# A change to a kernel

A Trainium2 kernel in raw Bass. Each change is traced through the code before it is run; then its result is given, and at the end why.

## The inputs

The reference program's inputs, by name, type and shape:

~~~text
x: float32 [6250, 256]
src: int32 [206250]
dst: int32 [206250]
edge_attr_3: float32 [206250, 3]
L0_gnn_W: float32 [256, 256]
L0_gnn_a_src: float32 [8, 32]
L0_gnn_a_dst: float32 [8, 32]
L0_gnn_edge_W: float32 [256, 3]
L0_gnn_edge_b: float32 [256]
L0_gnn_bias: float32 [256]
L0_mix_Wqkv: float32 [768, 256]
L0_mix_bqkv: float32 [768]
L0_mix_Wproj: float32 [256, 256]
L0_mix_bproj: float32 [256]
L0_mix_temperature: float32 [1, 8, 1, 1]
L0_ffn_Wr: float32 [256, 8]
L0_ffn_br: float32 [8]
L0_ffn_W1: float32 [8, 256, 256]
L0_ffn_b1: float32 [8, 256]
L0_ffn_g1: float32 [8, 256]
L0_ffn_be1: float32 [8, 256]
L0_ffn_m1: float32 [8, 256]
L0_ffn_v1: float32 [8, 256]
L0_ffn_W2: float32 [8, 256, 256]
L0_ffn_b2: float32 [8, 256]
L0_ffn_g2: float32 [8, 256]
L0_ffn_be2: float32 [8, 256]
L0_ffn_m2: float32 [8, 256]
L0_ffn_v2: float32 [8, 256]
L0_ffn_Wo: float32 [8, 256, 256]
L0_ffn_bo: float32 [8, 256]
~~~

## The kernel

This version passes the check below. Parts that the changes do not touch are left out, as marked.

~~~python
import numpy as np
import concourse.bass as bass
import concourse.mybir as mybir
from contextlib import ExitStack
F32 = mybir.dt.float32
BF16 = mybir.dt.bfloat16
I32 = mybir.dt.int32
ALU = mybir.AluOpType
ACT = mybir.ActivationFunctionType
AX = mybir.AxisListType.X
P = 128
C = 256
H = 8
HD = C // H
EXPERTS = 8
LN_EPS = 1e-5
NORM_EPS = 1e-12
BN_EPS = 1e-3
# ... lines 19 to 25 left out
VE = HD + 1
SRC_W = H * VE
# ... lines 28 to 31 left out
TG = 2
GE = TG * P
WN = P // 2
# ... lines 35 to 38 left out
def wait(eng, sem, value):
    if not (isinstance(value, int) and value <= 0):
        eng.wait_ge(sem, value)
def ready(eng, sem, k, u, inc=1):
    wait(eng, sem[u], inc * (k + 1))
def freed(eng, sem, k, u, inc=1):
    wait(eng, sem[u], inc * k)
def before(eng, sem, k, u, inc=1):
# ... lines 47 to 60 left out
def skewed(eng, n, ahead, body):
    def two(k):
        ahead(2 * k + 1, k, 1)
        body(2 * k, k, 0)
        ahead(2 * k + 2, k + 1, 0)
        body(2 * k + 1, k, 1)
    ahead(0, 0, 0)
    half = (n - 1) // 2
    turns(eng, half, two)
    if n % 2 == 0:
        ahead(n - 1, half, 1)
        body(n - 2, half, 0)
        body(n - 1, half, 1)
    else:
        body(n - 1, half, 0)
# ... lines 76 to 101 left out
def staggered(eng, n, ring, lead, ahead, body):
    def turn(k, end=ring):
        for u in range(ring):
            if u + lead < end:
                ahead(k * ring + u + lead, k + (u + lead) // ring, (u + lead) % ring)
            body(k * ring + u, k, u)
# ... lines 108 to 114 left out
class Kit:
    def __init__(self, nc, stack, tag=""):
        self.nc, self.stack, self.tag, self.sems = nc, stack, tag, []
    def sb(self, name, shape, dt=F32):
        return self.stack.enter_context(self.nc.sbuf_tensor(self.tag + name, shape, dt))
    def ps(self, name, shape, dt=F32):
        return self.stack.enter_context(self.nc.psum_tensor(self.tag + name, shape, dt))
    def sem(self, name):
        self.sems.append(self.nc.alloc_semaphore(self.tag + name))
        return self.sems[-1]
# ... lines 125 to 127 left out
    def sem2(self, name, slots=2):
        return [self.sem(f"{name}_{u}") for u in range(slots)]
def row(d, i):
    return d[bass.ds(i, 1)]
def stage_constants(nc, dims, ins, keep):
    NT, N = dims["NT"], dims["N"]
    with ExitStack() as st:
# ... lines 135 to 137 left out
        stats = s.sb("stats", [P, NT, 6])
        t0 = s.sb("t0", [P, NT])
        t1 = s.sb("t1", [P, NT])
        mean = s.sb("mean", [P, NT])
        var = s.sb("var", [P, NT])
# ... lines 143 to 145 left out
        ps_b = s.ps("ps_b", [1, C])
# ... lines 147 to 150 left out
        NX = 7
        XB = NT // NX
        x_in = [s.sem(f"x_in{b}") for b in range(NX)]
        w_in = s.sem("w_in")
# ... lines 155 to 158 left out
        stats_made = s.sem("stats_made")
        step = s.sem("step")
        var_made = s.sem("var_made")
        std_made = s.sem("std_made")
# ... lines 163 to 203 left out
                def link(ins_):
                    n[0] += 1
                    ins_.then_inc(step, 1)
                    dve.wait_ge(step, n[0])
# ... lines 208 to 240 left out
                link(nc.vector.scalar_tensor_tensor(out=keep["nmr"][:], in0=mean[:], scalar=-1.0, in1=keep["rstd"][:],
                                                    op0=ALU.mult, op1=ALU.mult))
        s.free()
def stage_heads(nc, dims, ins, keep, scr):
    NT = dims["NT"]
    R = 4
    V, A, PE = nc.vector, nc.scalar, nc.tensor
    with ExitStack() as st:
        s = Kit(nc, st, "h_")
        xn = s.sb("xn", [P, R, C])
# ... lines 251 to 254 left out
        ps_t = [s.ps(f"ps_t{u}", [P, 2, P]) for u in range(R)]
        ps_h = [s.ps(f"ps_h{u}", [P, 512]) for u in range(R)]
        xn_made = s.sem("xn_made")
# ... lines 258 to 268 left out
        with nc.Block() as block:
            @block.vector
            def _(dve):
                V.memset(keep["ones3"][:], 1.0)
                def normalise(i):
                    wait(dve, xt_done, i - R + 1)
                    V.tensor_scalar(xn[:, i % R, :], keep["x_all"][:, i, :], keep["rstd"][:, i:i + 1], keep["nmr"][:, i:i + 1],
                                    ALU.mult, ALU.add).then_inc(xn_made, 1)
# ... lines 277 to 297 left out
            def _(act):
                def put(i):
                    act.wait_ge(xt_done, i + 1)
                    A.copy(keep["xnT"][:, :, i * P:(i + 1) * P], ps_t[i % R][:]).then_inc(xnT_made, 1)
# ... lines 302 to 318 left out
            def _(pe):
                def turn(i):
                    pe.wait_ge(xn_made, i + 1)
                    wait(pe, xnT_made, i - R + 1)
                    for c in range(2):
                        last = PE.transpose(ps_t[i % R][:, c, :], xn[:, i % R, c * P:(c + 1) * P], keep["ident"][:])
                    last.then_inc(xt_done, 1)
# ... lines 326 to 354 left out
def stage_kv(nc, dims, ins, keep, scr):
    NT, N = dims["NT"], dims["N"]
    V, A, PE = nc.vector, nc.scalar, nc.tensor
    RF, TD = 4, 2 * TG
    NA = dims["NA"]
    RL, GL = HD + 1 + HD, HD + 1
    HH = H // 2
    with ExitStack() as st:
# ... lines 363 to 370 left out
        zeros = s.sb("zeros", [P, 512])
# ... lines 372 to 378 left out
        ps_g = [s.ps(f"ps_g{c}", [P, 512]) for c in range(2)]
# ... lines 380 to 382 left out
        ps_t = s.ps("ps_t", [P, 2, P])
# ... lines 384 to 409 left out
        with nc.Block() as block:
# ... lines 411 to 465 left out
            def _(pe):
# ... lines 467 to 480 left out
                def turn(i):
                    pe.wait_ge(q_made, i + 1)
                    wait(pe, qT_made, i)
                    for c in range(2):
                        last = PE.transpose(ps_t[:, c, :], qs[:, i % 2, c * P:(c + 1) * P], keep["ident"][:])
                    last.then_inc(qt_done, 1)
# ... lines 487 to 535 left out
            def _(dve):
                V.memset(kp[:, :, :, KO - 1:KO], 1.0)
                V.memset(zeros[:], 0.0).then_inc(set_up, 1)
                V.tensor_scalar(nhalf[:], keep["ident"][:], -0.5, None, ALU.mult).then_inc(half_made, 1)
# ... lines 540 to 549 left out
                def invert(i):
                    u = i % 2
                    dve.wait_ge(f_raw, i + 1)
                    V.reciprocal(fac[:, u, :], fac[:, u, :]).then_inc(fac_made, 1)
                    if i == NT - 1:
                        dve.wait_ge(fac_made, NT)
                        V.tensor_scalar(fac[:, u, :], fac[:, u, :], keep["in_range"][:, 0:1], None, ALU.mult).then_inc(masked, 1)
# ... lines 557 to 641 left out
def stage_mix(nc, dims, ins, keep, scr):
    NT, N, NP, NA = dims["NT"], dims["N"], dims["NP"], dims["NA"]
    SB = 7
    NS = NT // SB
    W = SB * P // 2
# ... lines 647 to 650 left out
    V, A, PE = nc.vector, nc.scalar, nc.tensor
    qT = keep["qT"]
    with ExitStack() as st:
# ... lines 654 to 657 left out
        pq = s.sb("pq", [P, W])
# ... lines 659 to 667 left out
        ps_n = [s.ps(f"ps_n{u}", [P, 512]) for u in range(2)]
# ... lines 669 to 699 left out
        with nc.Block() as block:
# ... lines 701 to 797 left out
            def _(dve):
                def quadratic(u):
# ... lines 800 to 813 left out
                    V.reciprocal(den[:], den[:]).then_inc(den_inv, 1)
                def invert(u):
                    dve.wait_ge(den_inv, u + 1)
                    wait(dve, rd_made, u)
                    V.tensor_copy(rows_d[:], den[:].unsqueeze(2).to_broadcast([P, M, HD])).then_inc(rows_made, 1)
                    dve.wait_ge(rows_made, u + 1)
                    wait(dve, yn_made, u - 1)
                    V.transpose(rd[:, u % 2, :], rows_d[:].rearrange("p m i -> p (m i)")).then_inc(rd_made, 1)
                def divide(u):
                    hb, c = u // 2, u % 2
                    dve.wait_ge(weighed, 4 * u + 4)
                    dve.wait_ge(rd_made, u + 1)
                    wait(dve, o_done, SB * (hb // 2 - 1))
                    V.scalar_tensor_tensor(out=ynT[:, hb // 2 % 2, c, hb % 2 * W:(hb % 2 + 1) * W], in0=ps_n[u % 2][:, 0:W], scalar=keep["v0"][:, c:c + 1],
                                           in1=rd[:, u % 2, :], op0=ALU.add, op1=ALU.mult).then_inc(yn_made, 1)
                def residual(i):
                    sb, t = i // SB, i % SB
                    dve.wait_ge(o_done, i + 1)
                    dve.wait_ge(x_in[sb % 2], 16 * (sb // 2 + 1))
                    V.tensor_tensor(xr[:, sb % 2, t, :], ps_o[:, 0:C], xr[:, sb % 2, t, :], ALU.add).then_inc(res_made, 1)
# ... lines 834 to 847 left out
    NT = -(-N // P)
# ... lines 849 to 855 left out
def lay_out(a):
    a = {n: np.asarray(v) for n, v in a.items()}
    N, E = a["x"].shape[0], a["src"].shape[0]
    d = plan_dims(N, E)
    NT, T = d["NT"], d["T"]
# ... lines 861 to 898 left out
    o["temp"] = a["L0_mix_temperature"].reshape(H)
    dst = np.full(T * GE, 1 << 20, np.int32)
    dst[:E] = a["dst"]
    src = np.zeros(T * GE, np.int32)
    src[:E] = a["src"]
    prev = np.full(T * GE, -1, np.int32)
    prev[1:] = dst[:-1]
    o["dst_rows"] = np.concatenate([prev.reshape(T, GE)[:, :1], dst.reshape(T, GE)], axis=1)
    o["group_last"] = np.ascontiguousarray(dst.reshape(T, GE)[:, GE - 1:])
    o["src_rows"] = src.reshape(T, GE)
    ea = np.zeros((T * GE, EF), np.float32)
    ea[:E] = a["edge_attr_3"]
    o["edge_f"] = np.ascontiguousarray(ea.reshape(T, GE, EF).transpose(0, 2, 1)).reshape(T, EF * GE)
    o["w_edge"] = np.concatenate([a["L0_gnn_edge_W"].T, a["L0_gnn_edge_b"][None]], axis=0)
    for n in ("W1", "W2", "Wo"):
        o[n] = np.ascontiguousarray(a["L0_ffn_" + n].reshape(EXPERTS, 2, P, C).transpose(2, 0, 1, 3))
    for n in ("b1", "g1", "be1", "m1", "v1", "b2", "g2", "be2", "m2", "v2"):
# ... lines 916 to 925 stand in the diff
    TB = -(-T // P)
    SB = 8
    SP = S // SB
    SH = S // 2
    PW = 3 * GE + 2
    FX = EF * GE
    KS = 2 * KW
    with ExitStack() as st:
# ... lines 934 to 967 left out
        f_in = s.sem2("f_in", SB)
# ... lines 969 to 974 left out
        ps_t = [s.ps(f"ps_t{u}", [P, TG, P]) for u in range(2)]
        l_in = s.sem("l_in")
        iotas = s.sem("iotas")
        step = s.sem("step")
# ... lines 979 to 995 left out
        put = s.sem("put")
        stored = s.sem("stored")
        with nc.Block() as block:
            @block.sync
            def _(sp):
# ... lines 1001 to 1004 left out
                sp.dma_start(scr["turns"][:, 0:KS].unsqueeze(0), trow_i[:].rearrange("p (w k) -> p w k", k=KS)).then_inc(stored, 16)
                sp.dma_start(scr["turns"][:, KS:2 * KS].unsqueeze(0), jrow_i[:].rearrange("p (w k) -> p w k", k=KS)).then_inc(stored, 16)
# ... lines 1007 to 1018 left out
                sp.wait_ge(put, 2 * SB)
# ... lines 1020 to 1068 left out
                        last = nc.tensor.transpose(ps_t[b % 2][:, t, 0:SP], x, keep["ident"][0:SP, 0:SP])
# ... lines 1070 to 1073 left out
                def link(ins_):
                    n[0] += 1
                    ins_.then_inc(step, 1)
                    dve.wait_ge(step, n[0])
# ... lines 1078 to 1145 left out
def backwards(v, lo, hi):
    step, n = v.ap[1]
    return bass.AP(v.tensor, v.offset + (hi - 1) * step, [v.ap[0], [-step, hi - lo]])
def stage_edges(nc, dims, ins, keep, scr):
    D, NW, NJ, T = dims["D"], dims["NW"], dims["NJ"], dims["T"]
    KS = 2 * KW
# ... lines 1152 to 1154 left out
    R = 15
    RL = 3
    RP = 2
    V, A, PE = nc.vector, nc.scalar, nc.tensor
    sums = keep["sums"]
    with ExitStack() as st:
# ... lines 1161 to 1208 left out
        ps_p, ps_g = ps_x[:, 0:GE], ps_x[:, GE + 4 * KS:GE + 4 * KS + H]
        ps_end, ps_c = ps_x[0:H, GE:GE + 2 * KS], ps_x[:, GE + 2 * KS:GE + 4 * KS]
        c_in = s.sem("c_in")
        w_in = s.sem("w_in")
# ... lines 1213 to 1253 left out
        shifted = s.sem("shifted")
# ... lines 1255 to 1271 left out
        with nc.Block() as block:
# ... lines 1273 to 1470 left out
            def _(dve):
# ... lines 1472 to 1512 left out
                def back(w):
                    dve.wait_ge(run_made, w + 1)
                    V.tensor_tensor_scan(backwards(seg[:], 0, GE), backwards(pen_w[:, w % 2, :], 1, GE + 1), backwards(run_f[:], 0, GE), NEG, ALU.add, ALU.max).then_inc(seg_made, 1)
# ... lines 1516 to 1520 left out
                def chain_runs(w):
# ... lines 1522 to 1525 left out
                    V.tensor_tensor_scan(runs[:, u, 1:2 * KS + 1], chain_w[:, u, 0, :], ps_end, runs[:, u, 0:1], ALU.add, ALU.max).then_inc(chained, 1)
                def carry_on(w):
                    u = w % 2
                    dve.wait_ge(chained, w + 1)
                    V.tensor_tensor(carry[:], runs[:, u, 0:2 * KS], chain_w[:, u, 1, :], ALU.add).then_inc(carry_made, 1)
                    V.tensor_copy(runs[:, 1 - u, 0:1], runs[:, u, KS:KS + 1]).then_inc(kept, 1)
                def fall(w):
                    dve.wait_ge(carry_made, w + 1)
                    V.tensor_scalar(gap[:], carry[:, 0:1], runs[:, w % 2, 2 * KS:2 * KS + 1], 0.0, ALU.subtract, ALU.min).then_inc(gap_made, 1)
# ... lines 1535 to 1537 left out
                def pick_sum(w):
                    dve.wait_ge(picked_made, w + 1)
                    V.reduce_sum(cfb[:], picked[:], AX).then_inc(cfb_made, 1)
                def lead(w):
                    dve.wait_ge(cfb_made, w + 1)
                    V.scalar_tensor_tensor(out=seg[:], in0=pen_w[:, w % 2, GE + 1:2 * GE + 1], scalar=cfb[:, 0:1], in1=seg[:], op0=ALU.add, op1=ALU.max).then_inc(led_made, 1)
                def shift(w):
                    dve.wait_ge(led_made, w + 1)
                    V.scalar_tensor_tensor(out=seg[:], in0=pen_w[:, w % 2, 2 * GE + 1:3 * GE + 1], scalar=cfb[:, 1:2], in1=seg[:], op0=ALU.add, op1=ALU.max).then_inc(tops_made, 1)
                    dve.wait_ge(tops_made, w + 1)
                    V.tensor_tensor(sc[:], sc[:], seg[:], ALU.subtract).then_inc(shifted, 1)
                def rescale(w, j):
                    dve.wait_ge(a_made, w + 1)
                    V.tensor_scalar(fac[:], ps_g, first[:, w % 2, 0:1], first[:, w % 2, 1:2], ALU.mult, ALU.add).then_inc(fac_made, 1)
# ... lines 1552 to 1554 left out
                    V.tensor_tensor(y, y, fac[:].unsqueeze(2).to_broadcast([P, H, VE]), ALU.mult).then_inc(scaled, 1)
                def add(d, sub):
# ... lines 1557 to 1565 left out
                    V.tensor_tensor(y, ps_a[:, sub, 0:SRC_W], y, ALU.add).then_inc(added, 1)
                def weigh(d):
# ... lines 1568 to 1570 left out
                    V.tensor_tensor(v, v, a_w[:, w % 2, k].unsqueeze(3).to_broadcast([P, TD, H, HD]), ALU.mult).then_inc(weighed, 1)
                spreader(0)
                NZ = -(-NJ // LAG)
                for tau in range(D + LAG + 1):
# ... lines 1575 to 1579 left out
                    if tau < LAG:
                        V.memset(sums[:, tau * NZ:min(NJ, (tau + 1) * NZ), :], 0.0).then_inc(cleared, 1)
# ... lines 1582 to 1602 left out
                    elif chain == 1:
                        fall(w - 1)
                    elif chain == 2:
                        lead(w - 1)
                    if tau >= LAG + 1:
                        add(tau - LAG - 1, 1)
                    if chain == 0:
                        both_ends(w - 1)
                    elif chain == 2:
                        shift(w - 1)
                    elif chain == 3:
                        weigh(tau - LAG)
        s.free()
def stage_combine(nc, dims, ins, keep, scr):
# ... lines 1617 to 1691 stand in the diff
                def link(ins_):
                    n[0] += 1
                    ins_.then_inc(step, 1)
                    dve.wait_ge(step, n[0])
                def invert(i):
                    u = i % R
                    dve.wait_ge(banded[u], i // R + 1)
                    V.tensor_scalar(den[:, i % 2], ps_n[u][:, 0:SRC_W].rearrange("p (h e) -> p h e", e=VE)[:, :, 0], DEN_MIN, None, ALU.max).then_inc(den_made, 1)
                def divide(i):
                    u = i % R
                    dve.wait_ge(den_made, i + 1)
                    V.reciprocal(inv[:, i % 2], den[:, i % 2]).then_inc(inv_made, 1)
# ... lines 1704 to 1819 stand in the diff
    SB = 7
    NS = NT // SB
    W = SB * P // 2
# ... lines 1823 to 1856 stand in the diff
                turns(sp, NS, body)
# ... lines 1858 to 1898 stand in the diff
                        for q in range(4):
                            m, hf = q // 2, q % 2
                            act.wait_ge(l1_done[q], turn + 1)
                            wait(act, l2_done[3], turn)
                            nc.scalar.activation(h1[:, m, hf * W:(hf + 1) * W], ps[q][:, 0:W], ACT.Relu,
                                                 scale=scale["1"][:, e, m:m + 1], bias=shift["1"][:, e, m:m + 1]).then_inc(h1_made[q], 1)
                        for q in range(4):
                            m, hf = q // 2, q % 2
                            act.wait_ge(l2_done[q], turn + 1)
                            wait(act, o_done[3], turn)
                            nc.scalar.activation(h2[:, m, hf * W:(hf + 1) * W], ps[q][:, 0:W], ACT.Relu,
                                                 scale=scale["2"][:, e, m:m + 1], bias=shift["2"][:, e, m:m + 1]).then_inc(h2_made[q], 1)
                turns(act, NS, body)
            @block.tensor
            def _(pe):
# ... lines 1914 to 1920 stand in the diff
                            for c in range(2):
                                last = nc.tensor.matmul(ps[q][:, 0:W], w["W1"][:, e, c, m * P:(m + 1) * P],
                                                        keep["xT"][:, c, bass.ds(i * 2 * W + hf * W, W)],
                                                        start=(c == 0), stop=(c == 1))
                            last.then_inc(l1_done[q], 1)
                        for q in range(4):
                            m, hf = q // 2, q % 2
                            pe.wait_ge(h1_made[hf], turn + 1)
                            pe.wait_ge(h1_made[2 + hf], turn + 1)
                            pe.wait_ge(h1_made[q], turn + 1)
                            for c in range(2):
                                last = nc.tensor.matmul(ps[q][:, 0:W], w["W2"][:, e, c, m * P:(m + 1) * P],
                                                        h1[:, c, hf * W:(hf + 1) * W], start=(c == 0), stop=(c == 1))
                            last.then_inc(l2_done[q], 1)
                        for b in range(SB):
                            q, r = b // 2, b % 2
                            if b in (0, SB // 2):
                                for m in range(2):
                                    pe.wait_ge(h2_made[2 * m + (b > 0)], turn + 1)
                            if r == 0:
                                wait(pe, o_added[q], turn * (2 if q < 3 else 1))
                            for c in range(2):
                                last = nc.tensor.matmul(ps_o[q][:, r, :], h2[:, c, b * P:(b + 1) * P], w["Wo"][:, e, c, :],
                                                        start=(c == 0), stop=(c == 1))
# ... lines 1945 to 1948 left out
def build(nc, dims, ins, out):
    NT, S = dims["NT"], dims["S"]
    def dram(name, shape, dt=F32):
        return nc.dram_tensor("scratch_" + name, shape, dt, kind="Internal").ap()
    NJ, NW, KS = dims["NJ"], dims["NW"], 2 * KW
    scr = dict(
        src_rows=dram("src_rows", (NT, P, SRC_W)), dst_parts=dram("dst_parts", (NJ, 2, WN, HALF), BF16),
        x_mix=dram("x_mix", (NT, P, C)),
# ... lines 1957 to 1962 left out
    with ExitStack() as whole:
        kit = Kit(nc, whole, "k_")
        keep = dict(ident=kit.sb("ident", [P, P]), iota_row=kit.sb("iota_row", [P, P]), iota_p=kit.sb("iota_p", [P, 1]))
        with ExitStack() as part:
            kit = Kit(nc, part, "kn_")
            keep.update(
                x_all=kit.sb("x_all", [P, NT, C]), w_proj=kit.sb("w_proj", [P, 2, C]), ones3=kit.sb("ones3", [3, P], BF16),
                b_rows=kit.sb("b_rows", [3, 3 * C], BF16), gq=kit.sb("gq", [P, 2, 4, P]), own_blk=kit.sb("own_blk", [P, 2, P]), lin_blk=kit.sb("lin_blk", [P, 2, P]),
                den_blk=kit.sb("den_blk", [P, 2, P]), ls=kit.sb("ls", [P, 2]), v0=kit.sb("v0", [P, 2]))
            keep["qT"] = keep["x_all"][:].rearrange("p t c -> p (t c)").rearrange("p (c n) -> p c n", c=2)
            with ExitStack() as nodes:
                kit = Kit(nc, nodes, "kq_")
                keep.update(
                    w_h=kit.sb("w_h", [P, 2, SRC_W]), w_qkv=kit.sb("w_qkv", [P, 2, 3 * C]), b_parts=kit.sb("b_parts", [1, 3, 3 * C], BF16),
                    c_out=kit.sb("c_out", [P, 2 * H]), in_range=kit.sb("in_range", [P, 1]),
                    rstd=kit.sb("rstd", [P, NT]), nmr=kit.sb("nmr", [P, NT]))
                stage_constants(nc, dims, ins, keep)
                stage_plan(nc, dims, ins, keep, scr)
                keep["xnT"] = kit.sb("xnT", [P, 2, NT * P])
                stage_heads(nc, dims, ins, keep, scr)
                stage_kv(nc, dims, ins, keep, scr)
            stage_mix(nc, dims, ins, keep, scr)
        with ExitStack() as part:
            kit = Kit(nc, part, "ke_")
            keep["sums"] = kit.sb("sums", [P, NJ, SRC_W])
# ... lines 1988 to 1997 stand in the diff
    import numpy as np
    import concourse.bacc as bacc
    from concourse.bass_utils import run_bass_kernel_spmd
    arrays, dims = lay_out(inputs)
    nc = bacc.Bacc("TRN2", target_bir_lowering=False, num_devices=1)
    ins = {n: nc.dram_tensor("in_" + n, a.shape, mybir.dt.from_np(a.dtype), kind="ExternalInput").ap() for n, a in arrays.items()}
    out = nc.dram_tensor("out_rows", (dims["NT"] * P, C), F32, kind="ExternalOutput").ap()
    build(nc, dims, ins, out.rearrange("(t p) c -> p t c", p=P))
    r = run_bass_kernel_spmd(nc, [{"in_" + n: np.ascontiguousarray(a) for n, a in arrays.items()}], core_ids=[0])
    return r.results[0]["out_rows"][:dims["N"]]
~~~

## The check

Each version is built for the chip and then run in the instruction-level simulator with its race detector on. The run must end, and the outputs must be finite and agree with the reference within bounds. A version can fail by a data race, a semaphore race, a deadlock, NaN or inf, wrong values, a read of memory that it has not written, or a refusal by the build. The simulator fills memory that was never written with NaN and refuses most reads of bytes that still belong to an earlier tile.

## Change 1, to the kernel above

~~~diff
--- before.py
+++ after.py
@@ -916,10 +916,7 @@
         o[n] = cols(a["L0_ffn_" + n])
     o["Wr"] = halves(a["L0_ffn_Wr"])
     o["br"] = a["L0_ffn_br"]
-    bo = np.zeros((P // EXPERTS, EXPERTS, P // EXPERTS, C), np.float32)
-    for b in range(P // EXPERTS):
-        bo[b, :, b, :] = a["L0_ffn_bo"]
-    o["bo_blocks"] = bo.reshape(P, P // EXPERTS, C)
+    o["bo"] = a["L0_ffn_bo"]
     return o, d
 def stage_plan(nc, dims, ins, keep, scr):
     T, S, NJ, NW = dims["T"], dims["S"], dims["NJ"], dims["NW"]
@@ -1617,75 +1614,78 @@
     NT = dims["NT"]
     SB = 7
     NG = NT // SB
-    BB = P // EXPERTS
-    NB = -(-NT // BB)
     R = 3
-    V = nc.vector
-    sums = keep["sums"]
-    x1, gate = keep["y_all"], keep["gate"]
+    LATE = 2 * SB + R + 2
+    V, A, PE = nc.vector, nc.scalar, nc.tensor
+    sums, norm = keep["sums"], keep["norm"]
+    x1, gate, xT = keep["y_all"], keep["gate"], keep["xT"]
     with ExitStack() as st:
         s = Kit(nc, st, "b_")
         band_sum = s.sb("band_sum", [P, WN])
         wr = s.sb("wr", [P, 2, EXPERTS])
         br = s.sb("br", [P, EXPERTS])
-        bo = s.sb("bo", [P, BB, C])
-        xm = s.sb("xm", [P, 2, SB, C])
+        agg = s.sb("agg", [P, 2, C])
         den = s.sb("den", [P, 2, H])
         inv = s.sb("inv", [P, 2, H])
         stats = s.sb("stats", [P, NT, 6])
-        t0 = s.sb("t0", [P, NT])
-        t1 = s.sb("t1", [P, NT])
-        mean = s.sb("mean", [P, NT])
+        total = s.sb("total", [P, NT])
+        apart = s.sb("apart", [P, NT])
+        var = s.sb("var", [P, NT])
         rstd = s.sb("rstd", [P, NT])
         nmr = s.sb("nmr", [P, NT])
-        xn = s.sb("xn", [P, 2, C])
-        xT = s.sb("xT", [P, 2, 2, P])
-        lg = s.sb("lg", [P, NT, EXPERTS])
-        gateT = s.sb("gateT", [P, NB, P])
+        top = s.sb("top", [P, NT])
+        lg = agg[:].rearrange("p u c -> p (u c)")[:, 0:NT * EXPERTS].rearrange("p (t e) -> p t e", e=EXPERTS)
         ps_n = [s.ps(f"ps_n{u}", [P, 512]) for u in range(R)]
         ps_t = [s.ps(f"ps_t{u}", [P, 2, P]) for u in range(2)]
-        ps_g = s.ps("ps_g", [P, NB, P])
-        ps_b = [s.ps(f"ps_b{u}", [P, 2, C]) for u in range(2)]
-        ps_l = [ps_n[u][:, 0:EXPERTS] for u in range(2)]
+        ps_l = s.ps("ps_l", [P, NT, EXPERTS])
         w_in = s.sem("w_in")
         band_in = s.sem("band_in")
-        xm_in = s.sem2("xm_in")
+        norm_in = s.sem("norm_in")
+        experts_in = s.sem("experts_in")
+        xm_in = [s.sem(f"xm_in{g}") for g in range(NG)]
         banded = s.sem2("banded", R)
         den_made = s.sem("den_made")
         inv_made = s.sem("inv_made")
         divided = s.sem2("divided", R)
-        div_made = s.sem("div_made")
         x1_made = s.sem("x1_made")
-        step = s.sem("step")
         stats_made = s.sem("stats_made")
+        total_made = s.sem("total_made")
+        apart_made = s.sem("apart_made")
+        within_made = s.sem("within_made")
+        between_made = s.sem("between_made")
         var_made = s.sem("var_made")
         std_made = s.sem("std_made")
+        rstd_made = s.sem("rstd_made")
         norm_made = s.sem("norm_made")
-        xn_made = s.sem2("xn_made")
-        turned_x = s.sem2("turned_x")
-        xT_made = s.sem2("xT_made")
-        xT_kept = s.sem2("xT_kept")
-        logits_done = s.sem2("logits_done")
-        lg_made = s.sem2("lg_made")
+        xn_made = s.sem("xn_made")
+        turned_x = s.sem("turned_x")
+        xT_made = s.sem("xT_made")
+        logits_done = s.sem("logits_done")
+        step = s.sem("step")
         shifted = s.sem("shifted")
         exps = s.sem("exps")
-        gate_made = s.sem("gate_made")
-        gate_turned = s.sem("gate_turned")
-        gateT_made = s.sem("gateT_made")
-        bias_done = s.sem2("bias_done")
-        bias_added = s.sem2("bias_added")
-        NP = -(-NT // 2)
+        veps_made = s.sem("veps_made")
+        vstd_made = s.sem("vstd_made")
+        def batch(g):
+            return slice(SB * g, SB * (g + 1))
         with nc.Block() as block:
             @block.sync
             def _(sp):
                 sp.dma_start(band_sum[:], ins["band_sum"]).then_inc(band_in, 16)
                 for g in range(NG):
-                    wait(sp, x1_made, SB * (g - 1))
-                    sp.dma_start(xm[:, g % 2], scr["x_mix"][g * SB:(g + 1) * SB].rearrange("g p w -> p g w")).then_inc(xm_in[g % 2], 16)
-                    if g == 0:
+                    sp.dma_start(x1[:, batch(g), :], scr["x_mix"][batch(g)].rearrange("g p w -> p g w")).then_inc(xm_in[g], 16)
+                    if g == 1:
                         sp.dma_start(wr[:], ins["Wr"]).then_inc(w_in, 16)
                         sp.dma_start(br[:], ins["br"].partition_broadcast(P)).then_inc(w_in, 16)
-                        sp.dma_start(bo[:], ins["bo_blocks"]).then_inc(w_in, 16)
+                        for n in ("b1", "g1", "be1", "m1", "v1", "b2", "g2", "be2", "m2", "v2"):
+                            sp.dma_start(norm[n][:], ins[n]).then_inc(norm_in, 16)
+                for u in range(R):
+                    sp.wait_ge(banded[u], len(range(u, NT, R)))
+                for e in range(EXPERTS):
+                    for m, n in enumerate(("W1", "W2", "Wo")):
+                        sp.dma_start(keep["weights"][:, m, e], ins[n][:, e]).then_inc(experts_in, 16)
+                sp.dma_start(keep["bo"].rearrange("p e c -> p (e c)"), ins["bo"].rearrange("e c -> (e c)").partition_broadcast(P)).then_inc(experts_in, 16)
+                sp.wait_ge(experts_in, 16 * (3 * EXPERTS + 1))
             @block.vector
             def _(dve):
                 n = [0]
@@ -1704,116 +1704,147 @@
                     if i > 0:
                         residual(i - 1)
                     dve.wait_ge(inv_made, i + 1)
-                    V.tensor_tensor(x1[:, i, :].rearrange("p (h d) -> p h d", d=HD),
+                    wait(dve, x1_made, i - 1)
+                    V.tensor_tensor(agg[:, i % 2, :].rearrange("p (h d) -> p h d", d=HD),
                                     ps_n[u][:, 0:SRC_W].rearrange("p (h e) -> p h e", e=VE)[:, :, 1:VE],
                                     inv[:, i % 2].unsqueeze(2).to_broadcast([P, H, HD]), ALU.mult).then_inc(divided[u], 1)
                 def residual(i):
                     g = i // SB
                     if i % SB == 0:
-                        dve.wait_ge(xm_in[g % 2], 16 * (g // 2 + 1))
+                        dve.wait_ge(xm_in[g], 16)
                     dve.wait_ge(divided[i % R], i // R + 1)
-                    V.tensor_tensor(x1[:, i, :], x1[:, i, :], xm[:, g % 2, i % SB, :], ALU.add).then_inc(x1_made, 1)
+                    V.tensor_tensor(x1[:, i, :], agg[:, i % 2, :], x1[:, i, :], ALU.add).then_inc(x1_made, 1)
                 def measure(i):
                     dve.wait_ge(x1_made, i + 1)
                     V.bn_stats(stats[:, i, :], x1[:, i, :]).then_inc(stats_made, 1)
-                for i in range(NT):
-                    invert(i)
-                    if i > 1:
+                def add_means(g):
+                    b = batch(g)
+                    dve.wait_ge(stats_made, SB * (g + 1))
+                    V.tensor_tensor(apart[:, b], stats[:, b, 1], stats[:, b, 4], ALU.subtract).then_inc(apart_made, 1)
+                    V.tensor_tensor(total[:, b], stats[:, b, 1], stats[:, b, 4], ALU.add).then_inc(total_made, 1)
+                def within(g):
+                    b = batch(g)
+                    V.scalar_tensor_tensor(out=var[:, b], in0=stats[:, b, 2], scalar=C * LN_EPS, in1=stats[:, b, 5], op0=ALU.add, op1=ALU.add).then_inc(within_made, 1)
+                def between(g):
+                    b = batch(g)
+                    dve.wait_ge(apart_made, g + 1)
+                    V.scalar_tensor_tensor(out=apart[:, b], in0=apart[:, b], scalar=0.25, in1=apart[:, b], op0=ALU.mult, op1=ALU.mult).then_inc(between_made, 1)
+                def variance(g):
+                    b = batch(g)
+                    dve.wait_ge(within_made, g + 1)
+                    dve.wait_ge(between_made, g + 1)
+                    V.scalar_tensor_tensor(out=var[:, b], in0=var[:, b], scalar=1.0 / C, in1=apart[:, b], op0=ALU.mult, op1=ALU.add).then_inc(var_made, 1)
+                def inverse(g):
+                    b = batch(g)
+                    dve.wait_ge(std_made, g + 1)
+                    V.reciprocal(rstd[:, b], var[:, b]).then_inc(rstd_made, 1)
+                def offset(g):
+                    b = batch(g)
+                    dve.wait_ge(rstd_made, g + 1)
+                    dve.wait_ge(total_made, g + 1)
+                    V.scalar_tensor_tensor(out=nmr[:, b], in0=total[:, b], scalar=-0.5, in1=rstd[:, b], op0=ALU.mult, op1=ALU.mult).then_inc(norm_made, 1)
+                for i in range(NT + 2):
+                    if i < NT:
+                        invert(i)
+                    j, g = (i - 2) % SB, (i - 2) // SB - 1
+                    if i >= 2:
                         measure(i - 2)
-                    divide(i)
-                residual(NT - 1)
-                measure(NT - 2)
-                measure(NT - 1)
-                dve.wait_ge(stats_made, NT)
-                link(V.tensor_tensor(t0[:], stats[:, :, 1], stats[:, :, 4], ALU.add))
-                link(V.tensor_scalar(mean[:], t0[:], 0.5, None, ALU.mult))
-                link(V.tensor_tensor(t0[:], stats[:, :, 1], stats[:, :, 4], ALU.subtract))
-                link(V.tensor_tensor(t0[:], t0[:], t0[:], ALU.mult))
-                link(V.tensor_scalar(t0[:], t0[:], 0.25, LN_EPS, ALU.mult, ALU.add))
-                link(V.tensor_tensor(t1[:], stats[:, :, 2], stats[:, :, 5], ALU.add))
-                V.scalar_tensor_tensor(out=t1[:], in0=t1[:], scalar=1.0 / C, in1=t0[:], op0=ALU.mult, op1=ALU.add).then_inc(var_made, 1)
-                dve.wait_ge(std_made, 1)
-                link(V.reciprocal(rstd[:], t1[:]))
-                V.scalar_tensor_tensor(out=nmr[:], in0=mean[:], scalar=-1.0, in1=rstd[:], op0=ALU.mult, op1=ALU.mult).then_inc(norm_made, 1)
-                dve.wait_ge(w_in, 48)
-                def keep_turned(i, k, u):
-                    ready(dve, xT_made, k, u)
-                    V.tensor_copy(keep["xT"][:, :, bass.ds(i * P, P)], xT[:, u]).then_inc(xT_kept[u], 1)
-                def logits(i, k, u):
-                    ready(dve, logits_done, k, u)
-                    V.tensor_tensor(lg[:, bass.ds(i, 1), :], ps_l[u].unsqueeze(1), br[:].unsqueeze(1), ALU.add).then_inc(lg_made[u], 1)
-                skewed(dve, NT, keep_turned, logits)
-                ready(dve, lg_made, NT // 2, 0)
-                link(V.reduce_max(t0[:], lg[:], AX))
-                V.tensor_tensor(lg[:], lg[:], t0[:].unsqueeze(2).to_broadcast([P, NT, EXPERTS]), ALU.subtract).then_inc(shifted, 1)
+                    if g >= 0:
+                        if j == 0:
+                            add_means(g)
+                        elif j == 1:
+                            within(g)
+                        elif j == 2:
+                            variance(g)
+                        elif j == 4:
+                            inverse(g)
+                    if i < NT:
+                        divide(i)
+                    elif i == NT:
+                        residual(NT - 1)
+                    if g >= 0:
+                        if j == 1:
+                            between(g)
+                        elif j == 5:
+                            offset(g)
+                g = NG - 1
+                add_means(g)
+                within(g)
+                between(g)
+                variance(g)
+                inverse(g)
+                offset(g)
+                dve.wait_ge(norm_in, 160)
+                for q in "12":
+                    V.tensor_scalar(norm["v" + q][:], norm["v" + q][:], BN_EPS, None, ALU.add).then_inc(veps_made, 1)
+                for q in "12":
+                    link(V.tensor_tensor(norm["b" + q][:], norm["b" + q][:], norm["m" + q][:], ALU.subtract))
+                for m, q in enumerate("12"):
+                    dve.wait_ge(vstd_made, m + 1)
+                    link(V.reciprocal(norm["v" + q][:], norm["v" + q][:]))
+                    link(V.tensor_tensor(norm["g" + q][:], norm["g" + q][:], norm["v" + q][:], ALU.mult))
+                    link(V.tensor_tensor(norm["b" + q][:], norm["b" + q][:], norm["g" + q][:], ALU.mult))
+                    link(V.tensor_tensor(norm["b" + q][:], norm["b" + q][:], norm["be" + q][:], ALU.add))
+                dve.wait_ge(w_in, 32)
+                dve.wait_ge(logits_done, NT)
+                dve.wait_ge(x1_made, NT)
+                link(V.tensor_tensor(lg, ps_l[:], br[:].unsqueeze(1).to_broadcast([P, NT, EXPERTS]), ALU.add))
+                link(V.reduce_max(top[:], lg, AX))
+                V.tensor_tensor(lg, lg, top[:].unsqueeze(2).to_broadcast([P, NT, EXPERTS]), ALU.subtract).then_inc(shifted, 1)
                 dve.wait_ge(exps, 1)
-                link(V.reduce_sum(t0[:], lg[:], AX))
-                link(V.reciprocal(t0[:], t0[:]))
-                V.tensor_tensor(gate[:], lg[:], t0[:].unsqueeze(2).to_broadcast([P, NT, EXPERTS]), ALU.mult).then_inc(gate_made, 1)
-                for n_ in range(NP):
-                    k, u = n_ // 2, n_ % 2
-                    b = min(2, NT - 2 * n_)
-                    ready(dve, bias_done, k, u)
-                    v = x1[:, 2 * n_:2 * n_ + b, :]
-                    V.tensor_tensor(v, ps_b[u][:, 0:b, :], v, ALU.add).then_inc(bias_added[u], 1)
+                link(V.reduce_sum(top[:], lg, AX))
+                link(V.reciprocal(top[:], top[:]))
+                link(V.tensor_tensor(gate[:], lg, top[:].unsqueeze(2).to_broadcast([P, NT, EXPERTS]), ALU.mult))
             @block.scalar
             def _(act):
-                act.wait_ge(var_made, 1)
-                nc.scalar.activation(t1[:], t1[:], ACT.Sqrt).then_inc(std_made, 1)
-                act.wait_ge(norm_made, 1)
-                def normalise(i, k, u):
-                    freed(act, turned_x, k, u)
-                    nc.scalar.activation(xn[:, u, :], x1[:, bass.ds(i, 1), :].rearrange("p o c -> p (o c)"), ACT.Identity,
-                                         scale=rstd[:, bass.ds(i, 1)], bias=nmr[:, bass.ds(i, 1)]).then_inc(xn_made[u], 1)
-                def put(i, k, u):
-                    ready(act, turned_x, k, u)
-                    freed(act, logits_done, k, u)
-                    freed(act, xT_kept, k, u)
-                    nc.scalar.copy(xT[:, u], ps_t[u][:]).then_inc(xT_made[u], 1)
-                skewed(act, NT, normalise, put)
+                def normalise(i):
+                    A.activation(xT[:, :, i * P:(i + 1) * P], x1[:, i, :].rearrange("p (c n) -> p c n", c=2), ACT.Identity, scale=rstd[:, i:i + 1], bias=nmr[:, i:i + 1]).then_inc(xn_made, 1)
+                def put(i):
+                    act.wait_ge(turned_x, i + 1)
+                    A.copy(xT[:, :, i * P:(i + 1) * P], ps_t[i % 2][:]).then_inc(xT_made, 1)
+                def root(g):
+                    act.wait_ge(var_made, g + 1)
+                    A.activation(var[:, batch(g)], var[:, batch(g)], ACT.Sqrt).then_inc(std_made, 1)
+                root(0)
+                for g in range(NG):
+                    act.wait_ge(norm_made, g + 1)
+                    for i in range(SB * g, SB * (g + 1)):
+                        normalise(i)
+                    if g + 1 < NG:
+                        root(g + 1)
+                    for i in range(SB * g, SB * (g + 1)):
+                        put(i)
+                for m, q in enumerate("12"):
+                    act.wait_ge(veps_made, m + 1)
+                    A.activation(norm["v" + q][:], norm["v" + q][:], ACT.Sqrt).then_inc(vstd_made, 1)
                 act.wait_ge(shifted, 1)
-                nc.scalar.activation(lg[:], lg[:], ACT.Exp).then_inc(exps, 1)
-                act.wait_ge(gate_turned, 1)
-                for b in range(NB):
-                    m = min(P, NT * EXPERTS - b * P)
-                    nc.scalar.copy(gateT[0:m, b, :], ps_g[0:m, b, :]).then_inc(gateT_made, 1)
+                A.activation(lg, lg, ACT.Exp).then_inc(exps, 1)
             @block.tensor
             def _(pe):
+                def turn(i):
+                    pe.wait_ge(xn_made, i + 1)
+                    wait(pe, xT_made, i - 1)
+                    for c in range(2):
+                        last = PE.transpose(ps_t[i % 2][:, c, :], xT[:, c, i * P:(i + 1) * P], keep["ident"][:])
+                    last.then_inc(turned_x, 1)
+                def logits(i):
+                    pe.wait_ge(xT_made, i + 1)
+                    for c in range(2):
+                        last = PE.matmul(ps_l[:, i, :], xT[:, c, i * P:(i + 1) * P], wr[:, c, :], start=(c == 0), stop=(c == 1))
+                    last.then_inc(logits_done, 1)
                 pe.wait_ge(band_in, 16)
-                for i in range(NT):
-                    u = i % R
-                    wait(pe, divided[u], i // R)
-                    for b in range(2):
-                        last = nc.tensor.matmul(ps_n[u][b * WN:(b + 1) * WN, 0:SRC_W], band_sum[:], sums[:, 2 * i + b, :], start=True, stop=True)
-                    last.then_inc(banded[u], 1)
-                pe.wait_ge(w_in, 48)
-                def turn(i, k, u):
-                    ready(pe, xn_made, k, u)
-                    freed(pe, xT_made, k, u)
-                    for c in range(2):
-                        last = nc.tensor.transpose(ps_t[u][:, c, :], xn[:, u, c * P:(c + 1) * P], keep["ident"][:])
-                    last.then_inc(turned_x[u], 1)
-                def logits(i, k, u):
-                    ready(pe, xT_made, k, u)
-                    freed(pe, lg_made, k, u)
-                    for c in range(2):
-                        last = nc.tensor.matmul(ps_l[u], xT[:, u, c, :], wr[:, c, :], start=(c == 0), stop=(c == 1))
-                    last.then_inc(logits_done[u], 1)
-                skewed(pe, NT, turn, logits)
-                pe.wait_ge(gate_made, 1)
-                flat = gate[:].rearrange("p j e -> p (j e)")
-                for b in range(NB):
-                    m = min(P, NT * EXPERTS - b * P)
-                    last = nc.tensor.transpose(ps_g[0:m, b, :], flat[:, b * P:b * P + m], keep["ident"][:])
-                last.then_inc(gate_turned, 1)
-                pe.wait_ge(gateT_made, NB)
-                for n in range(NP):
-                    k, u = n // 2, n % 2
-                    freed(pe, bias_added, k, u)
-                    for i in range(2 * n, min(NT, 2 * n + 2)):
-                        m = min(P, NT * EXPERTS - i // BB * P)
-                        last = nc.tensor.matmul(ps_b[u][:, i % 2, :], gateT[0:m, i // BB, :], bo[0:m, i % BB, :], start=True, stop=True)
-                    last.then_inc(bias_done[u], 1)
+                pe.wait_ge(w_in, 32)
+                for i in range(NT + LATE + 2):
+                    if i < NT:
+                        u = i % R
+                        wait(pe, divided[u], i // R)
+                        for b in range(2):
+                            last = PE.matmul(ps_n[u][b * WN:(b + 1) * WN, 0:SRC_W], band_sum[:], sums[:, 2 * i + b, :], start=True, stop=True)
+                        last.then_inc(banded[u], 1)
+                    if 0 <= i - LATE < NT:
+                        turn(i - LATE)
+                    if 0 <= i - LATE - 1 < NT:
+                        logits(i - LATE - 1)
         s.free()
 def stage_experts(nc, dims, ins, keep, scr, out):
     NT = dims["NT"]
@@ -1823,34 +1854,21 @@
     with ExitStack() as st:
         s = Kit(nc, st, "e_")
         w = {n: keep["weights"][:, m] for m, n in enumerate(("W1", "W2", "Wo"))}
-        norm = {n: s.sb(n, [P, EXPERTS, 2]) for n in ("b1", "g1", "be1", "m1", "v1", "b2", "g2", "be2", "m2", "v2")}
-        scale = {n: s.sb(f"scale{n}", [P, EXPERTS, 2]) for n in "12"}
-        shift = {n: s.sb(f"shift{n}", [P, EXPERTS, 2]) for n in "12"}
-        h1 = s.sb("h1", [P, 2, 2 * W])
-        h2 = s.sb("h2", [P, 2, 2 * W])
+        scale, shift = {n: keep["norm"]["g" + n] for n in "12"}, {n: keep["norm"]["b" + n] for n in "12"}
+        h1, h2 = (keep["spare"][:, m * 4 * W:(m + 1) * 4 * W].rearrange("p (c n) -> p c n", c=2) for m in range(2))
         ps = [s.ps(f"ps{b}", [P, 512]) for b in range(4)]
         ps_o = [s.ps(f"ps_o{b}", [P, 2, C]) for b in range(4)]
-        norm_in = s.sem("norm_in")
-        w_in = [s.sem(f"w_in{e}") for e in range(EXPERTS)]
-        step = s.sem("step")
-        veps_made = s.sem("veps_made")
-        std_made = s.sem("std_made")
-        norm_made = s.sem("norm_made")
         l1_done = [s.sem(f"l1_done{q}") for q in range(4)]
         h1_made = [s.sem(f"h1_made{q}") for q in range(4)]
         l2_done = [s.sem(f"l2_done{q}") for q in range(4)]
         h2_made = [s.sem(f"h2_made{q}") for q in range(4)]
         o_done = [s.sem(f"o_done{b}") for b in range(4)]
+        b_added = [s.sem(f"b_added{b}") for b in range(4)]
         o_added = [s.sem(f"o_added{b}") for b in range(4)]
         out_stored = s.sem("out_stored")
         with nc.Block() as block:
             @block.sync
             def _(sp):
-                for n in norm:
-                    sp.dma_start(norm[n][:], ins[n]).then_inc(norm_in, 16)
-                for e in range(EXPERTS):
-                    for n in w:
-                        sp.dma_start(w[n][:, e], ins[n][:, e]).then_inc(w_in[e], 16)
                 def body(i):
                     sp.wait_ge(o_added[3], EXPERTS * (i + 1))
                     sp.dma_start(out[:, bass.ds(i * SB, SB), :], keep["y_all"][:, bass.ds(i * SB, SB), :]).then_inc(out_stored, 16)
@@ -1858,41 +1876,27 @@
                 sp.wait_ge(out_stored, 16 * NS)
             @block.vector
             def _(dve):
-                n = [0]
-                def link(ins_):
-                    n[0] += 1
-                    ins_.then_inc(step, 1)
-                    dve.wait_ge(step, n[0])
-                dve.wait_ge(norm_in, 160)
                 V = nc.vector
-                for q in "12":
-                    V.tensor_scalar(norm["v" + q][:], norm["v" + q][:], BN_EPS, None, ALU.add).then_inc(veps_made, 1)
-                for m, q in enumerate("12"):
-                    dve.wait_ge(std_made, m + 1)
-                    link(V.reciprocal(norm["v" + q][:], norm["v" + q][:]))
-                    link(V.tensor_tensor(scale[q][:], norm["g" + q][:], norm["v" + q][:], ALU.mult))
-                    link(V.tensor_tensor(shift[q][:], norm["b" + q][:], norm["m" + q][:], ALU.subtract))
-                    link(V.tensor_tensor(shift[q][:], shift[q][:], scale[q][:], ALU.mult))
-                    V.tensor_tensor(shift[q][:], shift[q][:], norm["be" + q][:], ALU.add).then_inc(norm_made, 1)
                 def body(i):
                     for e in range(EXPERTS):
                         turn = i * EXPERTS + e
                         for b in range(SB):
+                            q = b // 2
+                            wait(dve, o_added[q], turn * (2 if q < 3 else 1))
+                            y = keep["y_all"][:, bass.ds(i * SB + b, 1), :].rearrange("p o c -> p (o c)")
+                            V.scalar_tensor_tensor(out=y, in0=keep["bo"][:, e, :], scalar=keep["gate"][:, bass.ds(i * SB + b, 1), e:e + 1].rearrange("p o e -> p (o e)"),
+                                                   in1=y, op0=ALU.mult, op1=ALU.add).then_inc(b_added[q], 1)
+                        for b in range(SB):
                             q, r = b // 2, b % 2
                             if r == 0:
                                 dve.wait_ge(o_done[q], turn + 1)
-                            pq = 2 if q < 3 else 1
-                            wait(dve, o_added[q], turn * pq)
+                            dve.wait_ge(b_added[q], (turn + 1) * (2 if q < 3 else 1))
                             y = keep["y_all"][:, bass.ds(i * SB + b, 1), :].rearrange("p o c -> p (o c)")
                             V.scalar_tensor_tensor(out=y, in0=ps_o[q][:, r, :], scalar=keep["gate"][:, bass.ds(i * SB + b, 1), e:e + 1].rearrange("p o e -> p (o e)"),
                                                    in1=y, op0=ALU.mult, op1=ALU.add).then_inc(o_added[q], 1)
                 turns(dve, NS, body)
             @block.scalar
             def _(act):
-                for m, q in enumerate("12"):
-                    act.wait_ge(veps_made, m + 1)
-                    nc.scalar.activation(norm["v" + q][:], norm["v" + q][:], ACT.Sqrt).then_inc(std_made, 1)
-                act.wait_ge(norm_made, 2)
                 def body(i):
                     for e in range(EXPERTS):
                         turn = i * EXPERTS + e
@@ -1914,7 +1918,6 @@
                 def body(i):
                     for e in range(EXPERTS):
                         turn = i * EXPERTS + e
-                        pe.wait_ge(w_in[e], 48)
                         for q in range(4):
                             m, hf = q // 2, q % 2
                             wait(pe, h2_made[q], turn)
@@ -1988,10 +1991,12 @@
             stage_edges(nc, dims, ins, keep, scr)
             kit = Kit(nc, part, "kx_")
             flat = keep["sums"][:].rearrange("p j w -> p (j w)")
-            NX, NE = 2 * NT * P, 3 * EXPERTS * 2 * C
+            NE, NB = 3 * EXPERTS * 2 * C, EXPERTS * C
             keep.update(y_all=kit.sb("y_all", [P, NT, C]), gate=kit.sb("gate", [P, NT, EXPERTS]),
-                        xT=flat[:, 0:NX].rearrange("p (c n) -> p c n", c=2),
-                        weights=flat[:, NX:NX + NE].rearrange("p (m e c n) -> p m e c n", m=3, e=EXPERTS, c=2))
+                        xT=kit.sb("xT", [P, 2, NT * P]), norm={n + q: kit.sb(n + q, [P, EXPERTS, 2]) for q in "12" for n in ("b", "g", "be", "m", "v")},
+                        weights=flat[:, 0:NE].rearrange("p (m e c n) -> p m e c n", m=3, e=EXPERTS, c=2),
+                        bo=flat[:, NE:NE + NB].rearrange("p (e c) -> p e c", e=EXPERTS),
+                        spare=flat[:, NE + NB:])
             stage_combine(nc, dims, ins, keep, scr)
             stage_experts(nc, dims, ins, keep, scr, out)
 def kernel(**inputs):
~~~

### Trace

1. The hunks in order.
- `lay_out`: `bo_blocks` gives way to `o["bo"]`, shape [8, 256].
- `stage_combine` buffers: `bo`, `xm`, `xn`, `gateT` and the small xT go. `agg`, `total`, `apart`, `var`, `top` come; `lg` becomes a view of `agg`; PSUM becomes ps_n x3, ps_t x2, `ps_l`.
- sync: x_mix is loaded straight into `x1`; norm vectors, expert weights and `bo` are loaded here, the latter over `sums`.
- vector: statistics per group of 7, then batch-norm folding, then softmax.
- scalar: normalise writes into `xT`, and put overwrites it with the transpose.
- tensor: band sums, with turn and logits LATE = 19 trips later.
- `stage_experts`: norm work and weight loads removed, h1/h2 in `spare`, a bias pass with `b_added`; the `w_in[e]` wait removed.
- `build`: xT and norm are own tensors; weights, bo and spare are views of `sums`.

2. Sizes. `batch` and `NS = NT // SB` need NT divisible by 7. `XB = NT // NX` with NX = 7 agrees. NT's value is not printed. `lg` needs NT*8 <= 512, so NT <= 64; `ps_l` [P, NT, 8] fp32 takes NT*32 bytes, one 2 KiB bank at NT <= 64. The removed `gateT` held NB = ceil(NT/16) blocks and `ps_g` [P, NB, P] fitted a bank at NB <= 4, so NT <= 64 there too, if it was one bank. PSUM: 3 + 2 + 1 = 6 banks.

3. Does the flat view of `sums` hold everything? NE = 3*8*2*256 = 12288, NB = 2048, sum 14336; h1 and h2 take 4W each with W = 448, so 3584 in all. The need is 17920 floats. `sums` has NJ*264. The band sum reads `sums[:, 2*i + b]` up to 2*NT-1, so NJ >= 2*NT; at NT = 49, 98*264 = 25872, enough. The former layout needed 2*NT*128 + 12288 = 24832 at NT = 49, and fitted 25872; at NT = 56 it was 26624 against 29568. At NT = 35, 21248 against 18480 did not fit, so the former slice bounds NT: 264*2NT >= 256NT + 12288 gives NT >= 45.2 where NJ = 2NT. So NT is 49, 56 or 63, and 17920 fits.

4. SBUF space. Added: xT 2*NT*128*4 = 50176 bytes at NT = 49, norm 10*64 = 640. `sums` 103488, y_all 50176, gate 1568, const about 1028. Sum 207076 before the stage. Stage_combine adds band_sum 256, wr 64, br 32, agg 2048, den and inv 64 each, stats 1176, six [P, NT] tensors of 196 = 1176. Total 4880.

5. The sum in bytes: 512 + 512 + 4 = 1028 ; 103488; y_all 49*256*4 = 50176; gate 49*32 = 1568; xT 50176; norm 640. Together 207076; with 4880 it is 211956. The usable size is about 208 KiB = 212992 bytes (224 active less 16). Margin under 900 bytes, 212992 being a rough figure. Check each small one: 256 + 64 = 320; wr is [P,2,8] = 64, br 32; recount: 256 + 64 + 32 + 2048 + 128 = 2528; stats 49*6*4 = 1176; six: total, apart, var, rstd, nmr, top = 1176. Sum 4880. It fits if NJ = 98. If NJ were 99, `sums` grows by 1056 bytes and the sum is 213012, over. How NJ is derived (`plan_dims`) is left out. At NT = 56 the three large tensors alone are 118272 + 57344*2 = 232960, over.

6. Does the old version bound NT? It held sums + y_all + gate + combine's xm 14336, bo 16384 and so on: at NT = 49, well inside; at 56, 118272 + 57344 + 1792 = 177408 plus about 40 KiB, near 218000, over. So NT = 49. The sizes of `agg` (named as scratch shared with `lg`) and of `spare` show the budget being packed to just such a limit. NJ = 98 is even with the 2*i + b use; an odd NJ has no printed reader. Whether the ceiling holds remains on an unseen count, and no printed line breaks it.

7. x1 loads. `y_all` is allocated after stage_edges; its bytes are former edge scratch, and stages are Blocks. DMA g writes x1[batch g]; `residual` waits `xm_in[g]` 16 at i % 7 == 0, one semaphore per DMA, full count. Later tiles of the group follow on the same queue. Closed.

8. agg slots. divide(i) writes agg[i%2]; the last reader is residual(i-2), incrementing x1_made to i-1: `wait(dve, x1_made, i - 1)`. In divide(i), residual(i-1) is issued before the product, after invert(i), and waits `divided[(i-1)%R]`. The inv[i%2] overwrite by the reciprocal at divide(i): its reader was divide(i-2)'s product, awaited by residual(i-2) on divided before. den[i%2] in invert(i): the reader was reciprocal(i-2), awaited by inv_made i-1 in divide(i-2). Closed.

9. Does ps_n free properly? PE at i waits divided[u] >= i//R. Readers are invert(i-3) and the product; the product waits inv_made, which follows den_made. Good. `banded[u]` finals: len(range(u, NT, 3)); on sync these gate the weight DMAs. The 49 band pairs read sums; the two matmuls of a pair complete in order, with the last increment. All reads of sums precede the weights.

10. Statistics. i = 2: measure(0). For group g, add_means at i with (i-2)%7 == 0 and (i-2)//7 - 1 = g: i = 9 for g = 0; measure(7) precedes it and stats_made >= 7 is satisfied by measures 0..6. But does the measure(7) increment make it ambiguous? The increments come from one in-order engine; measure(7) may complete only after the earlier. Measure(7) waits x1_made 8: residual(7) was issued in divide(8). Good. At i = 50, the last loop trip: i-2 = 48, j = 6, g = 5. i = 49: residual(48) is issued under `elif i == NT` after measure(47). measure(48) at i = 50 waits x1_made 49. Group 6 is handled after the loop.

11. within(g) has no wait of its own: it reads stats, and add_means(g) waited already on the same engine. between waits apart_made g+1. Within the tail the same. variance reads var and apart, with both waits. j = 1 does within then between, j = 2 variance. In group 0 variance increments var_made; ACT root does Sqrt in place, std_made; inverse at j == 4 waits std_made. ACT: root(0), then norm_made 1, normalise 0..6, root(1), put 0..6. Variance arithmetic: (M2a + M2b + C*eps)/C + 0.25*diff^2; right, the former line used the same (stats 2 and 5 added, over C).

12. Could ACT and DVE block each other? inverse(1) at i = 20 waits std_made 2, by ACT root(1), after normalise of group 0, needing norm_made 1 from offset(0) at i = 14. Root does not need PE. root(2) follows put of group 0, i.e. turned_x 1..7. PE runs turn(0) at its trip 19, turn(6) at 25. PE trip 25 needs divided[25%3] >= 8, from divide(22). DVE inverse(2) is at i - 2 = 7*3 + 4, i = 27, before divide(27). divide(22..26) are issued already, so PE reaches trip 25, and trip 24 (divide 21). Turn(6) also needs put(4). DVE inverse(g) is at i = 7g + 13, so divides up to 7g + 12 are out. It needs put(7(g-1)-1), turn(7g-8) at PE trip 7g + 11, which needs divide(7g + 8). Available. Also PE's trips before it need logits(7g-9) and xT_made of 7g-8, fine.

13. Does PE turn(i) outrun normalise? PE trip 19 waits xn_made 1, needing offset(0) at DVE trip 14, before which divide(13) needs band 13 already issued. In general turn(7g) at PE trip 7g + 19 stands on offset(g) at DVE trip 7g + 14, which needs bands up to 7g + 14. The band of trip 7g + 19 precedes it. Good. Turn(7g) waits normalise, after put of the previous group: turn(7g-1) is earlier. `turn(i)` waits xT_made i-1: put(i-2). No cycle. Last: trip 68 turn(48 at 67), logits(48) at 68; range ends 49 + 21 = 70.

14. In-place xT: normalise writes xT[i], turn reads it (two matmul-type operations), put waits turned_x i+1 before overwriting. logits waits xT_made i+1. ps_t[i%2] reuse: xT_made i-1. ACT's wait for PE is the WAR guard. Normalise reads x1[i], rstd, nmr: norm_made came from a DVE chain after measure of that group, which waited x1_made. Transpose orientation: normalise views x1 as c, n of [2,128], matching.

15. Shared PSUM bank: `ps_l` written by PE through the run, read by DVE after logits_done 49. Each matmul pair uses start on c == 0; that clears the bank's written bits, not data, and earlier columns are complete. ps_b gone. Softmax: lg over agg: residual reads done by `x1_made, NT`; divide's write precedes. `top` etc. linked. The final gate product is linked.

16. Norm folding: norm_in 160 is ten DMAs at 16, full total. veps twice; (b - m) then ACT Sqrt v; g *= 1/std; b = (b-m)*g + be. The in-place reciprocal follows vstd_made m+1. `link` waits each time, step from 0. The veps write of v is awaited by ACT. ACT reaches it after put(48), which needs PE alone. `w_in` 32: wr and br. Both in-place uses of all operands are legal.

17. Sync queue: `wr` is sent after g = 1's DMA and PE waits w_in 32 at the start; nothing on sync before it waits. experts_in 25*16 = 400 is awaited at the end before the block ends, so PE's removed `w_in[e]` wait is covered by the block boundary. The `bo` view merges "p e c -> p (e c)", contiguous; the source broadcast of (e c) gives [128, 2048]. `spare` [17920 - 14336 at least] is written only in experts.

18. Experts: bias STT for b waits o_added[q] >= turn*2 (1 for q = 3), all previous adds to y. The adds of the second pass wait b_added[q] >= (turn+1)*2 ((turn+1)*1 for q = 3): every b of the q. Each y is written once per pass. The removed wait on o_added in the second pass is implied by b_added. Out DMA waits o_added[3] >= 8(i+1): b = 6's last. Are b = 0..5 complete? The increments are on DVE, in order, as in the earlier form. Group i+1 touches other rows. PE's `wait(pe, o_added[q], turn*2)` still counts o adds only. Race detection on h1 first writes: `spare` was sums, last read in combine. At turn 0 `wait(... 0)` is skipped, as before.

19. Weighing. The orderings close. The riskiest new access is the weight DMA over `sums`, closed by `sp.wait_ge(banded[u], len(range(u, NT, R)))`. The remaining risk is SBUF space, less than 900 bytes under the limit on the NT = 49, NJ = 98 reading. The forecast is a pass, with a build refusal for space as the alternative.

Verdict before the run: it passes the check (chance of passing: 77 in 100).

### Result

The version passed the check. It also gave the right result on a Trainium2 chip.

## Why change 1 passed

A near version deadlocked:

~~~text
DeadlockException: Deadlock detected!
simulate(): machine quiescent with 28 timeline(s) still parked — deadlock:
  core 0 I-76492: parked on SemWait { wait: SyncWait { sync_type: semaphore, id: 111, ant_name: Some("b_banded_0"), wait_mode: sem_ge_imm, wait_value: Some(17), wait_reg: None }, receive_overhead_ns: 0 }
  core 0 I-76764: parked on SemWait { wait: SyncWait { sync_type: semaphore, id: 126, ant_name: Some("b_std_made"), wait_mode: sem_ge_imm, wait_value: Some(2), wait_reg: None }, receive_overhead_ns: 7 }
[cut]
~~~

From that version to this one:

~~~diff
--- before.py
+++ after.py
@@ -1616,5 +1616,5 @@
     NG = NT // SB
     R = 3
-    LATE = 2 * SB + R
+    LATE = 2 * SB + R + 2
     V, A, PE = nc.vector, nc.scalar, nc.tensor
     sums, norm = keep["sums"], keep["norm"]
@@ -1803,12 +1803,15 @@
                     act.wait_ge(turned_x, i + 1)
                     A.copy(xT[:, :, i * P:(i + 1) * P], ps_t[i % 2][:]).then_inc(xT_made, 1)
-                for g in range(NG):
+                def root(g):
                     act.wait_ge(var_made, g + 1)
                     A.activation(var[:, batch(g)], var[:, batch(g)], ACT.Sqrt).then_inc(std_made, 1)
+                root(0)
+                for g in range(NG):
                     act.wait_ge(norm_made, g + 1)
-                    normalise(SB * g)
                     for i in range(SB * g, SB * (g + 1)):
-                        if i + 1 < SB * (g + 1):
-                            normalise(i + 1)
+                        normalise(i)
+                    if g + 1 < NG:
+                        root(g + 1)
+                    for i in range(SB * g, SB * (g + 1)):
                         put(i)
                 for m, q in enumerate("12"):
~~~

The place most likely to break is the three-engine ring over DVE trip 20, and `root(g + 1)` issued before the `put` calls of group g keeps it open. The message parks one wait on `b_std_made` at 2. That is `inverse(1)`, issued in DVE trip 20 before `divide(20)`. The `b_banded_0` wait at 17 is then likely the sync queue's `sp.wait_ge(banded[u], len(range(u, NT, R)))`.

In the near version ACT reached the second Sqrt only after `put(6)`. That needs `turn(6)`, in PE trip 6 + 17 = 23, behind a band that waits `divided[2]` at 7, which is `divide(20)`. The ring closes. With the old ACT order, LATE = 19 would put `turn(6)` in trip 25, behind `divide(22)`, so the larger LATE alone cannot cure it (not run).

Now `root(1)` follows only `normalise(0)` to `normalise(6)`, and its `var_made` 2 comes from DVE trip 18. `root(2)` does follow `put(6)`, but `turn(6)` in PE trip 25 needs `divide(22)`, while `inverse(2)` stands in DVE trip 27. `put(0)` now follows `root(1)`; its first PE reader, `logits(0)`, is in trip 20, after the band of trip 18 that the variance needs. The deciding rule comes from the code: each queue's program order plus its waits.

The trace in hindsight. The forecast was right. Step 12 decided it, by setting the ACT roots against the DVE and PE trips. Two phrases there are false. "Root does not need PE": `root(1)` waits `var_made` 2, issued in DVE trip 18 after `invert(18)`, which waits for band 18 from PE. "PE's trips before it need logits(7g-9)": for g = 2, `logits(5)` comes after `turn(6)` in trip 25; the last one before it is `logits(4)`. No step tested `put(0)` behind `root(1)` against `logits(0)`. Step 1 puts both turn and logits 19 trips late; `logits(i - LATE - 1)` is 20 late, as step 13 counts it. Steps 2 to 6 inferred NT and NJ, whose defining lines are left out or show no value. The wait value 17 with NT divisible by 7 confirms NT = 49; the pass settles that the space fits.

To carry over. When a late stage is folded into an earlier pipelined loop across several in-order queues, write each cross-engine wait with its trip number and its place in the trip, and check that no producer sits behind work that needs a later instruction of the waiting engine; here `divide(20)` stood in the same trip as `inverse(1)`, after it.
